# Ordering of the transpose PSUM banks at the start of each pass, and the x0_ready counts around the final write-back

A Trainium2 kernel in raw Bass, reviewed for correctness before it was run.

## The reference

~~~python
import numpy as np
import jax
import jax.numpy as jnp
def _softmax(x, axis=-1):
    return jax.nn.softmax(x, axis=axis)
def _gelu(x):
    return jax.nn.gelu(x, approximate=True)
def _silu(x):
    return jax.nn.silu(x)
def _sigmoid(x):
    return jax.nn.sigmoid(x)
def _layernorm(x, axis=-1, eps=1e-05):
    m = jnp.mean(x, axis=axis, keepdims=True)
    v = jnp.var(x, axis=axis, keepdims=True)
    return (x - m) / jnp.sqrt(v + eps)
def _scatter_add(tgt, idx, src, axis=0):
    return tgt.at[idx].add(src)
def _segment_sum(src, seg, n):
    return jax.ops.segment_sum(src, seg, n)
kernel_name = 'mk_macaron_d1_jaxref_r8_287038'
def setup_inputs(seed: int=0):
    np.random.seed(seed)
    _w = jnp.asarray
    def _L0_attn_setup():
        import jax, jax.numpy as jnp
        import numpy as np
        N_HEADS = 1
        LATENT_DIM = 128
        SCALE = 1.0 / float(np.sqrt(LATENT_DIM * N_HEADS))
        key = jax.random.key(seed)
        kx, kq, ko = jax.random.split(key, 3)
        B, S, D = (4, 512, 128)
        x = jax.random.normal(kx, (B, S, D), dtype=jnp.float32)
        w_qkv = jax.random.normal(kq, (3 * N_HEADS * (LATENT_DIM // N_HEADS), D), dtype=jnp.float32) * 0.02
        w_o = jax.random.normal(ko, (LATENT_DIM, N_HEADS * (LATENT_DIM // N_HEADS)), dtype=jnp.float32) * 0.02
        return {'x': x, 'w_qkv': w_qkv, 'w_o': w_o}
    _L0_attn_in = _L0_attn_setup()
    def _L0_ffn_setup():
        import jax, jax.numpy as jnp
        import numpy as np
        DIM = 128
        DEPTH = 6
        HEADS = 16
        DIM_HEAD = 64
        WINDOW = 32
        INNER = HEADS * DIM_HEAD
        DIM_INNER = int(DIM * 4 * 2 / 3)
        QK_SCALE = 8.0
        def shift_tokens(t):
            a, s = jnp.split(t, 2, -1)
            s = jnp.pad(s, ((0, 0), (1, 0), (0, 0)))[:, :-1]
            return jnp.concatenate([a, s], -1)
        def l2norm(t):
            return t / jnp.maximum(jnp.linalg.norm(t, axis=-1, keepdims=True), 1e-12)
        def rotate_half(x):
            x1, x2 = jnp.split(x, 2, -1)
            return jnp.concatenate([-x2, x1], -1)
        def rotary_tables(n):
            half = jnp.arange(0, DIM_HEAD, 2, dtype=jnp.float32)
            inv_freq = 1.0 / 10000.0 ** (half / DIM_HEAD)
            t = jnp.arange(n, dtype=jnp.float32)
            freqs = t[:, None] * inv_freq[None, :]
            freqs = jnp.concatenate([freqs, freqs], -1)
            base_scale = (half + 0.4 * DIM_HEAD) / (1.4 * DIM_HEAD)
            power = (t - n // 2) / (WINDOW // 2)
            scale = base_scale[None, :] ** power[:, None]
            scale = jnp.concatenate([scale, scale], -1)
            return (freqs, scale)
        def local_attention(q, k, v):
            b, h, n, d = q.shape
            w = WINDOW
            nw = n // w
            bq = q.reshape(b, h, nw, w, d)
            bk = k.reshape(b, h, nw, w, d)
            bv = v.reshape(b, h, nw, w, d)
            def look(t):
                p = jnp.pad(t, ((0, 0), (0, 0), (1, 0), (0, 0), (0, 0)))
                return jnp.concatenate([p[:, :, :nw], p[:, :, 1:]], axis=3)
            bk2, bv2 = (look(bk), look(bv))
            seq = jnp.arange(n).reshape(nw, w)
            seq_p = jnp.pad(seq, ((1, 0), (0, 0)), constant_values=-1)
            jt = jnp.concatenate([seq_p[:nw], seq_p[1:]], axis=1)
            it = seq[:, :, None]
            jb = jt[:, None, :]
            mask = (it < jb) | (it > jb + w) | (jb == -1)
            sim = jnp.einsum('bhwie,bhwje->bhwij', bq, bk2) * QK_SCALE
            sim = jnp.where(mask, -jnp.finfo(sim.dtype).max, sim)
            attn = jax.nn.softmax(sim, -1)
            out = jnp.einsum('bhwij,bhwje->bhwie', attn, bv2)
            return out.reshape(b, h, n, d)
        def attn_layer(x, Wqkv, qs, ksc, Wo):
            b, n, _ = x.shape
            qkv = x @ Wqkv
            q, k, v = jnp.split(qkv, 3, -1)
            sh = lambda t: t.reshape(b, n, HEADS, DIM_HEAD).transpose(0, 2, 1, 3)
            q, k, v = (sh(q), sh(k), sh(v))
            q = l2norm(q) * qs
            k = l2norm(k) * ksc
            freqs, scale = rotary_tables(n)
            cos, sin = (jnp.cos(freqs), jnp.sin(freqs))
            q = q * cos * scale + rotate_half(q) * sin * scale
            inv = 1.0 / scale
            k = k * cos * inv + rotate_half(k) * sin * inv
            out = local_attention(q, k, v)
            out = out.transpose(0, 2, 1, 3).reshape(b, n, INNER)
            return out @ Wo
        def ffn_layer(x, g, bln, W1, b1, W2, b2):
            mu = x.mean(-1, keepdims=True)
            var = ((x - mu) ** 2).mean(-1, keepdims=True)
            xn = (x - mu) / jnp.sqrt(var + 1e-05) * g + bln
            hg = xn @ W1 + b1
            a, gate = jnp.split(hg, 2, -1)
            return a * jax.nn.gelu(gate, approximate=False) @ W2 + b2
        key = jax.random.key(seed)
        ks = jax.random.split(key, 8)
        B, N = (2, 256)
        init = lambda k, shape: jax.random.normal(k, shape, jnp.float32) * 0.02
        return {'x': jax.random.normal(ks[0], (B, N, DIM), jnp.float32), 'Wqkv': init(ks[1], (DEPTH, DIM, 3 * INNER)), 'q_scale': jnp.ones((DEPTH, DIM_HEAD), jnp.float32), 'k_scale': jnp.ones((DEPTH, DIM_HEAD), jnp.float32), 'Wo': init(ks[2], (DEPTH, INNER, DIM)), 'ln_g': jnp.ones((DEPTH, DIM), jnp.float32), 'ln_b': jnp.zeros((DEPTH, DIM), jnp.float32), 'W1': init(ks[3], (DEPTH, DIM, 2 * DIM_INNER)), 'b1': jnp.zeros((DEPTH, 2 * DIM_INNER), jnp.float32), 'W2': init(ks[4], (DEPTH, DIM_INNER, DIM)), 'b2': jnp.zeros((DEPTH, DIM), jnp.float32)}
    _L0_ffn_in = _L0_ffn_setup()
    _d = {'L0_attn_x': _L0_attn_in['x'], 'L0_attn_w_qkv': _L0_attn_in['w_qkv'], 'L0_attn_w_o': _L0_attn_in['w_o'], 'L0_ffn_Wqkv': _L0_ffn_in['Wqkv'], 'L0_ffn_q_scale': _L0_ffn_in['q_scale'], 'L0_ffn_k_scale': _L0_ffn_in['k_scale'], 'L0_ffn_Wo': _L0_ffn_in['Wo'], 'L0_ffn_ln_g': _L0_ffn_in['ln_g'], 'L0_ffn_ln_b': _L0_ffn_in['ln_b'], 'L0_ffn_W1': _L0_ffn_in['W1'], 'L0_ffn_b1': _L0_ffn_in['b1'], 'L0_ffn_W2': _L0_ffn_in['W2'], 'L0_ffn_b2': _L0_ffn_in['b2']}
    _x0 = _d['L0_attn_x']
    _d['L0_attn_x'] = jax.random.normal(jax.random.fold_in(jax.random.key(seed), 1), (4, 512, 128), dtype=_x0.dtype)
    del _x0
    return _d
def reference(L0_attn_x, L0_attn_w_qkv, L0_attn_w_o, L0_ffn_Wqkv, L0_ffn_q_scale, L0_ffn_k_scale, L0_ffn_Wo, L0_ffn_ln_g, L0_ffn_ln_b, L0_ffn_W1, L0_ffn_b1, L0_ffn_W2, L0_ffn_b2):
    def _L0_attn_ref(x, w_qkv, w_o):
        import jax, jax.numpy as jnp
        import numpy as np
        N_HEADS = 1
        LATENT_DIM = 128
        SCALE = 1.0 / float(np.sqrt(LATENT_DIM * N_HEADS))
        B, S, _ = x.shape
        qkv = jnp.einsum('bsd,fd->bsf', x, w_qkv)
        qkv = qkv.reshape(B, S, N_HEADS, 3 * LATENT_DIM).transpose(0, 2, 1, 3)
        q, k, v = jnp.split(qkv, 3, axis=-1)
        attn_logits = jnp.einsum('bhqd,bhkd->bhqk', q, k) * SCALE
        attention = jax.nn.softmax(attn_logits, axis=1)
        values = jnp.einsum('bhqk,bhkd->bhqd', attention, v)
        values = values.transpose(0, 2, 1, 3).reshape(B, S, N_HEADS * LATENT_DIM)
        return jnp.einsum('bsf,of->bso', values, w_o)
    def _L0_ffn_ref(x, Wqkv, q_scale, k_scale, Wo, ln_g, ln_b, W1, b1, W2, b2):
        import jax, jax.numpy as jnp
        import numpy as np
        DIM = 128
        DEPTH = 6
        HEADS = 16
        DIM_HEAD = 64
        WINDOW = 32
        INNER = HEADS * DIM_HEAD
        DIM_INNER = int(DIM * 4 * 2 / 3)
        QK_SCALE = 8.0
        def shift_tokens(t):
            a, s = jnp.split(t, 2, -1)
            s = jnp.pad(s, ((0, 0), (1, 0), (0, 0)))[:, :-1]
            return jnp.concatenate([a, s], -1)
        def l2norm(t):
            return t / jnp.maximum(jnp.linalg.norm(t, axis=-1, keepdims=True), 1e-12)
        def rotate_half(x):
            x1, x2 = jnp.split(x, 2, -1)
            return jnp.concatenate([-x2, x1], -1)
        def rotary_tables(n):
            half = jnp.arange(0, DIM_HEAD, 2, dtype=jnp.float32)
            inv_freq = 1.0 / 10000.0 ** (half / DIM_HEAD)
            t = jnp.arange(n, dtype=jnp.float32)
            freqs = t[:, None] * inv_freq[None, :]
            freqs = jnp.concatenate([freqs, freqs], -1)
            base_scale = (half + 0.4 * DIM_HEAD) / (1.4 * DIM_HEAD)
            power = (t - n // 2) / (WINDOW // 2)
            scale = base_scale[None, :] ** power[:, None]
            scale = jnp.concatenate([scale, scale], -1)
            return (freqs, scale)
        def local_attention(q, k, v):
            b, h, n, d = q.shape
            w = WINDOW
            nw = n // w
            bq = q.reshape(b, h, nw, w, d)
            bk = k.reshape(b, h, nw, w, d)
            bv = v.reshape(b, h, nw, w, d)
            def look(t):
                p = jnp.pad(t, ((0, 0), (0, 0), (1, 0), (0, 0), (0, 0)))
                return jnp.concatenate([p[:, :, :nw], p[:, :, 1:]], axis=3)
            bk2, bv2 = (look(bk), look(bv))
            seq = jnp.arange(n).reshape(nw, w)
            seq_p = jnp.pad(seq, ((1, 0), (0, 0)), constant_values=-1)
            jt = jnp.concatenate([seq_p[:nw], seq_p[1:]], axis=1)
            it = seq[:, :, None]
            jb = jt[:, None, :]
            mask = (it < jb) | (it > jb + w) | (jb == -1)
            sim = jnp.einsum('bhwie,bhwje->bhwij', bq, bk2) * QK_SCALE
            sim = jnp.where(mask, -jnp.finfo(sim.dtype).max, sim)
            attn = jax.nn.softmax(sim, -1)
            out = jnp.einsum('bhwij,bhwje->bhwie', attn, bv2)
            return out.reshape(b, h, n, d)
        def attn_layer(x, Wqkv, qs, ksc, Wo):
            b, n, _ = x.shape
            qkv = x @ Wqkv
            q, k, v = jnp.split(qkv, 3, -1)
            sh = lambda t: t.reshape(b, n, HEADS, DIM_HEAD).transpose(0, 2, 1, 3)
            q, k, v = (sh(q), sh(k), sh(v))
            q = l2norm(q) * qs
            k = l2norm(k) * ksc
            freqs, scale = rotary_tables(n)
            cos, sin = (jnp.cos(freqs), jnp.sin(freqs))
            q = q * cos * scale + rotate_half(q) * sin * scale
            inv = 1.0 / scale
            k = k * cos * inv + rotate_half(k) * sin * inv
            out = local_attention(q, k, v)
            out = out.transpose(0, 2, 1, 3).reshape(b, n, INNER)
            return out @ Wo
        def ffn_layer(x, g, bln, W1, b1, W2, b2):
            mu = x.mean(-1, keepdims=True)
            var = ((x - mu) ** 2).mean(-1, keepdims=True)
            xn = (x - mu) / jnp.sqrt(var + 1e-05) * g + bln
            hg = xn @ W1 + b1
            a, gate = jnp.split(hg, 2, -1)
            return a * jax.nn.gelu(gate, approximate=False) @ W2 + b2
        for i in range(DEPTH):
            x = attn_layer(shift_tokens(x), Wqkv[i], q_scale[i], k_scale[i], Wo[i]) + x
            x = ffn_layer(shift_tokens(x), ln_g[i], ln_b[i], W1[i], b1[i], W2[i], b2[i]) + x
        return x
    x = L0_attn_x
    x = x + 0.5 * _L0_ffn_ref(_layernorm(x, axis=-1), L0_ffn_Wqkv, L0_ffn_q_scale, L0_ffn_k_scale, L0_ffn_Wo, L0_ffn_ln_g, L0_ffn_ln_b, L0_ffn_W1, L0_ffn_b1, L0_ffn_W2, L0_ffn_b2)
    x = x + _L0_attn_ref(_layernorm(x, axis=-1), L0_attn_w_qkv, L0_attn_w_o)
    x = x + 0.5 * _L0_ffn_ref(_layernorm(x, axis=-1), L0_ffn_Wqkv, L0_ffn_q_scale, L0_ffn_k_scale, L0_ffn_Wo, L0_ffn_ln_g, L0_ffn_ln_b, L0_ffn_W1, L0_ffn_b1, L0_ffn_W2, L0_ffn_b2)
    return x
_drawn_inputs = setup_inputs
def setup_inputs(seed=0):
    import zlib
    import numpy as np
    out = dict(_drawn_inputs(seed))
    spreads = {'L0_ffn_q_scale': (1.0, 0.6),
     'L0_ffn_k_scale': (1.0, 0.6),
     'L0_ffn_ln_g': (1.0, 0.6),
     'L0_ffn_ln_b': (0.0, 0.8),
     'L0_ffn_b1': (0.0, 0.415),
     'L0_ffn_b2': (0.0, 0.1)}
    factors = {'L0_ffn_W1': 3.544}
    for name, (base, spread) in spreads.items():
        noise = np.random.default_rng([zlib.crc32(name.encode()), seed]).standard_normal(out[name].shape)
        drawn = base * np.exp(spread * noise) if base else spread * noise
        out[name] = jnp.asarray(drawn.astype(out[name].dtype))
    for name, factor in factors.items():
        out[name] = (out[name] * factor).astype(out[name].dtype)
    return out
~~~

## The kernel before

This version failed with a data race:

~~~text
PsumBankConflict: PSUM bank conflict (core 0): PE WRITE(tr0) and the earlier Activation READ(tr0) both use PSUM bank 0, partitions 0-31, and nothing orders them: the earlier instruction is Activation instruction #26 and engine PE is only synchronized with Activation instructions through #25. Two engines may not access one 2048-byte PSUM bank within the same 32-partition quadrant at the same time, reads included and whether or not their bytes overlap (here partitions 0-127 on Activation and 0-127 on PE): the bank is one single-ported RAM per partition and the hardware does not arbitrate. On trn2 the NEFF runs to completion and NRT reports TRAINIUM_NC_ERROR_TYPE_PSUM_COLLISION (NRT_EXEC_COMPLETED_WITH_ERR, code 1004), a colliding read can return corrupted data and a colliding Activation or DVE write is mostly dropped; measured for every pairing of a PE write, an Activation read or write and a DVE read or write in one block, clean across quadrants and across banks. Order the two with a semaphore wait, or put them on different banks. (neuron-cc's scheduler fences such pairs, in a pass concourse does not run; Tile serializes the accesses to each PSUM bank.)
Prior Instruction I-7024 : ACT Activation wait:S[o_ready]>=1 out=[dt.float32@vn0_set:[[520, 128], [65, 8], [1, 64]]] in=[dt.float32@tr0_set:[[512, 128], [1, 512]], 0, 1, 0] func=ActivationFunctionType.Copy  update:S[vn_ready]++1
[cut]
~~~

Parts that the change does not touch are left out, as marked.

~~~python
from contextlib import ExitStack
import concourse.bass as bass
import numpy as np
from concourse import mybir
F32 = mybir.dt.float32
BF16 = mybir.dt.bfloat16
F32R = mybir.dt.float32r
ALU = mybir.AluOpType
ACT = mybir.ActivationFunctionType
AX_X = mybir.AxisListType.X
P = 128
SEQS, SEQ = 4, 512
TPS = SEQ // P
DEPTH = 6
PASSES = 2
HEADS, DH = 16, 64
INNER = HEADS * DH
HALF = INNER // 2
UH = HEADS // 2
PAIRS = UH // 2
WIN = 32
WPT = P // WIN
KEYS = 2 * WIN
HID = int(P * 4 * 2 / 3)
CHUNKS = [(c, min(P, HID - c)) for c in range(0, HID, P)]
NCH = len(CHUNKS)
UPS = 2 * TPS
UPL = UPS * SEQS
UPP = UPL * DEPTH
QK_SCALE = 8.0
DV = DH + 1
NORM_LIMIT = 1e12
EPS = 1e-5
MASKED = -1e30
ONE, DMA_ONE = 1, 16
BLOCKS = 6
HS = SEQ // 2
MEAN_AT, VAR_AT, SPREAD_AT, GATED_AT, DOWN_AT = 3, 4, 5, 6, 7
TAIL = UPS
# ... lines 40 to 64 left out
def build(nc, x, w_qkv, w_o, Wqkv, Wo, W1, W2, scales_dram, vecs_dram, rot_dram, mask_dram, ident_dram, out):
    ctx = ExitStack()
    with ctx:
        def sb(name, shape, dt=F32):
            return ctx.enter_context(nc.sbuf_tensor(name, shape, dt))
        def sem(name):
            return ctx.enter_context(nc.semaphore(name))
# ... lines 72 to 132 left out
        tr0, tr1, s_ps, f_ps = (ctx.enter_context(nc.psum_tensor(n, [P, 512], F32)) for n in ("tr0", "tr1", "s_ps", "f_ps"))
        o_ps = ctx.enter_context(nc.psum_tensor("o_ps", [P, 2, 512], F32))
        qk_ps = ctx.enter_context(nc.psum_tensor("qk_ps", [P, 2, 512], F32))
# ... lines 136 to 167 left out
        qt_ready = sem("qt_ready")
        kt_ready = sem("kt_ready")
        s_ready = sem("s_ready")
        max_ready = sem("max_ready")
        dif_ready = sem("dif_ready")
        prob_ready = sem("prob_ready")
        ptp_ready = sem("ptp_ready")
        pt_ready = sem("pt_ready")
        vn_ready = sem("vn_ready")
        vhead_in = [sem(f"vhead_in{h}") for h in range(2)]
        vs_in = [sem(f"vs_in{h}") for h in range(2)]
# ... lines 179 to 182 left out
        otp_ready = sem("otp_ready")
        ot_ready = sem("ot_ready")
        y_ready = sem("y_ready")
        y_added = sem("y_added")
        fs_in = sem("fs_in")
        fcen_ready = sem("fcen_ready")
# ... lines 189 to 209 left out
        mac_ready = sem("mac_ready")
        x0_ready = sem("x0_ready")
        tx_ready = sem("tx_ready")
        tw_ready = sem("tw_ready")
# ... lines 214 to 218 left out
        def slots(p):
            return range(p * UPP - 2, (p + 1) * UPP + TAIL)
        def live(p, u):
            return p * UPP <= u < (p + 1) * UPP
        def ffn_of(p, n, at):
            it = n // UPS - 1
            return it if n % UPS == at and p * SEQS * DEPTH <= it < (p + 1) * SEQS * DEPTH else None
        def staged_for(p, n, at):
            it = n // UPS + 1
            return it if live(p, n) and n % UPS == at and it < (p + 1) * SEQS * DEPTH else None
        def layer_slot(p, n):
            return (n // UPL, n % UPL) if live(p, n) else (0, -1)
        def layers_done(p, it):
            return max(0, it - SEQS * (p * DEPTH) - SEQS + 1) + p * SEQS * DEPTH
        block = ctx.enter_context(nc.Block())
        @block.sync
        def _(sp):
# ... lines 236 to 244 left out
            def load_wo(g):
                sp.wait_ge(y_ready, ONE + UPL * max(0, g - 1))
                sp.dma_start(wo[g % 2][:, :, :, :, :].rearrange("p c g b n -> p (c g b n)"), Wo[g % DEPTH, :, :]).then_inc(wo_in, 16)
            def load_w1(g):
# ... lines 249 to 254 left out
            def stage_tokens(p, it):
                if it % (SEQS * DEPTH) < SEQS:
                    sp.wait_ge(mac_ready, SEQS * 2 * p + it % SEQS + 1)
                else:
                    sp.wait_ge(xa_ready, ONE + it - SEQS + 1)
                sp.wait_ge(xs_split, ONE + it)
# ... lines 261 to 263 left out
            def shift_ffn(it):
                sp.wait_ge(y_added, ONE + UPS * (it + 1))
                sp.wait_ge(fcen_ready, ONE + it)
                s = it % SEQS
                sp.dma_start(fs[0:DH, :], xa[0:DH, s, :]).then_inc(fs_in, 16)
                sp.dma_start(fs[DH:P, 1:SEQ], xa[DH:P, s, 0:SEQ - 1]).then_inc(fs_in, 16)
            def shift_values(U):
                TG, h = U // 2, U % 2
                sp.wait_ge(o_ready, ONE + max(0, U - 1))
                sp.wait_ge(vtail_in[h], TG * 16 + DMA_ONE)
                sp.dma_start(vs[h][0:WIN, :, :], vtail[h][0:WIN, :, :]).then_inc(vhead_in[h], 16)
                sp.wait_ge(vn_ready, ONE + U + 1)
                sp.dma_start(vs[h][WIN:P, :, :], vn[h][0:P - WIN, :, :]).then_inc(vs_in[h], 16)
                sp.wait_ge(vhead_in[h], TG * 16 + 16)
                sp.dma_start(vtail[h][0:WIN, :, :], vn[h][P - WIN:P, :, :]).then_inc(vtail_in[h], 16)
            load_block(0, 0)
            load_block(0, 1)
            sp.dma_start(rot_base[:, :, :, :, :].rearrange("p t c a d -> p (t c a d)"), rot_dram).then_inc(consts_in, 16)
            sp.dma_start(mask[:, :, :], mask_dram).then_inc(consts_in, 16)
            sp.dma_start(scales[:, :, :, :], scales_dram.unsqueeze(0).to_broadcast([P, DEPTH, 2, DH])).then_inc(vecs_in, 16)
            sp.dma_start(vecs[:, :, :], vecs_dram).then_inc(vecs_in, 16)
            sp.dma_start(wqkv_rows[:, :], w_qkv[2 * P:3 * P, :]).then_inc(mid_w_in, 16)
            sp.dma_start(wo_rows[:, :], w_o).then_inc(mid_w_in, 16)
            for b in range(2, BLOCKS):
                load_block(0, b)
            load_wo(0)
            load_w1(0)
            load_w2(0)
            for p in range(PASSES):
                stage_tokens(p, p * SEQS * DEPTH)
                for n in slots(p):
                    if live(p, n):
                        shift_values(n)
                    if (it := staged_for(p, n, 0)) is not None:
                        stage_tokens(p, it)
                    if (it := ffn_of(p, n, MEAN_AT - 1)) is not None:
                        shift_ffn(it)
                    g, m = layer_slot(p, n)
                    if g + 1 < PASSES * DEPTH:
                        if m >= 0 and m % 4 == 0 and m // 4 < BLOCKS:
                            load_block(g + 1, m // 4)
                        if m == 5:
                            load_wo(g + 1)
                        if m == 13:
                            load_w1(g + 1)
                    if m == 10 and g > 0:
                        load_w2(g)
            sp.wait_ge(tx_ready, 2 * SEQS)
            sp.wait_ge(x0_ready, 6 * SEQS)
            sp.dma_start(out.rearrange("(n p) d -> p n d", p=P), xtok[:, :, :]).then_inc(out_done, 16)
            sp.wait_ge(out_done, 16)
        @block.gpsimd
        def _(pool):
            for released in (halved, rn_ready, rot_added, w1_split, frstd_ready):
                pool.sem_inc(released, ONE)
            for h in range(2):
                nc.gpsimd.memset(vtail[h][:, :, :], 0.0).then_inc(zeros_ready, 1)
                nc.gpsimd.memset(kt[h][:, :, :], 0.0).then_inc(zeros_ready, 1)
                nc.gpsimd.memset(vn[h][:, :, DH:DV], 1.0).then_inc(zeros_ready, 1)
            nc.gpsimd.memset(mean_mat[:, :], 1.0 / P).then_inc(zeros_ready, 1)
            nc.gpsimd.memset(minus_half[:, :], -0.5).then_inc(zeros_ready, 1)
            nc.gpsimd.memset(xs[:, 0:1], 0.0).then_inc(zeros_ready, 1)
            nc.gpsimd.memset(fs[:, 0:1], 0.0).then_inc(zeros_ready, 1)
            pool.wait_ge(zeros_ready, 10)
            def split_low(g, b):
                k = g * BLOCKS + b
                pool.wait_ge(wqkv_hi_ready, k + 1)
                cols = slice(b * HALF, (b + 1) * HALF)
                nc.gpsimd.tensor_tensor(wqkv_lo[g % 2][:, cols], staging[k % 2][:, :], wqkv_hi[g % 2][:, cols], ALU.subtract
                                        ).then_inc(wqkv_split, 1)
            def split_w1(g):
                pool.wait_ge(w1_hi_ready, g + 1)
                nc.gpsimd.tensor_tensor(w1_lo[:, :], w1[:, :], w1_hi[:, :], ALU.subtract).then_inc(w1_split, 1)
            def rotary_tables(g, t):
                pool.wait_ge(rot_parts, ONE + UPL * max(0, g - 1))
                pool.wait_ge(vecs_in, 32)
                pool.wait_ge(consts_in, 48)
                nc.gpsimd.tensor_tensor(rot[g % 2][:, t, :, :, :].rearrange("p c a d -> p c (a d)"),
                                        rot_base[:, t, :, :, :].rearrange("p c a d -> p c (a d)"),
                                        scales[:, g % DEPTH, :, :].rearrange("p a d -> p (a d)").unsqueeze(1).to_broadcast([P, 2, 2 * DH]),
                                        ALU.mult).then_inc(rot_ready, 1)
            def half_squares(U):
                pool.wait_ge(sq_ready, ONE + U + 1)
                pool.wait_ge(ss_ready, ONE + U)
                nc.gpsimd.tensor_tensor(sq_half[:, :, :], sq[:, :, 0:DH // 2], sq[:, :, DH // 2:DH], ALU.add).then_inc(halved, 1)
            def add_rotated(U):
                pool.wait_ge(rot_parts, ONE + U + 1)
                h = U % 2
                nc.gpsimd.tensor_tensor(rot_c[h], rot_c[h], rot_s[h], ALU.add).then_inc(rot_added, 1)
            def inverse_norms(U):
                pool.wait_ge(ss_ready, ONE + U + 1)
                pool.wait_ge(qkn_ready, ONE + max(0, U - 1))
                h = U % 2
                nc.gpsimd.tensor_tensor(rn[h][:, :], ss[h][:, :], minus_half[:, :], ALU.pow).then_inc(rn_ready, 1)
            def macaron_std(n):
                s = n % SEQS
# ... lines 360 to 365 left out
            for p in range(PASSES):
                for s in range(SEQS):
                    macaron_std(2 * p * SEQS + s)
                for n in slots(p):
                    if live(p, n + 2):
                        half_squares(n + 2)
                    g, m = layer_slot(p, n)
                    if m == 9:
                        split_w1(g)
                    if g + 1 < PASSES * DEPTH:
                        if m >= 0 and m % 4 == 3 and m // 4 < BLOCKS:
                            split_low(g + 1, m // 4)
                        if m in (13, 17, 21, 25):
                            rotary_tables(g + 1, (m - 13) // 4)
                    if live(p, n + 2):
                        add_rotated(n + 2)
                        inverse_norms(n + 2)
# ... lines 383 to 389 left out
        def _(act):
            for released in (sq_ready, qt_ready, kt_ready, prob_ready, pt_ready, vn_ready, ot_ready, fd_ready, fsq_ready,
                             fn_hi_ready, gate_ready):
                act.sem_inc(released, ONE)
            act.wait_ge(consts_in, 48)
            nc.scalar.activation(ident16[:, :], ident[:, :], ACT.Copy).then_inc(consts_ready, 1)
            for s in range(SEQS):
                act.wait_ge(tx_ready, s + 1)
                nc.scalar.activation(x0[:, s, :], wide[s][:, :], ACT.Copy).then_inc(x0_ready, 1)
            def macaron_squares(n):
                s = n % SEQS
# ... lines 401 to 403 left out
            def split_high(g, b):
                k = g * BLOCKS + b
                act.wait_ge(block_in[k % 2], 16 * (k // 2 + 1))
                act.wait_ge(v_ready, ONE + UPL * max(0, g - 1))
                nc.scalar.activation(wqkv_hi[g % 2][:, b * HALF:(b + 1) * HALF], staging[k % 2][:, :], ACT.Copy
                                     ).then_inc(wqkv_hi_ready, 1)
# ... lines 410 to 413 left out
            def tokens_high(it):
                act.wait_ge(xs_in, 32 * it + 32)
                act.wait_ge(v_ready, ONE + UPS * max(0, it - 1))
                nc.scalar.activation(xs_hi[it % 2][:, :], xs[:, :], ACT.Copy).then_inc(xs_hi_ready, 1)
            def squares(U):
# ... lines 419 to 422 left out
            def queries(U):
                act.wait_ge(qtp_ready, ONE + U + 1)
                act.wait_ge(s_ready, ONE + max(0, U - 1))
                nc.scalar.activation(qt[U % 2][:, :, :].rearrange("p a n -> p (a n)"), tr0[:, :], ACT.Copy).then_inc(qt_ready, 1)
            def keys(U):
                act.wait_ge(ktp_ready, ONE + U + 1)
                at = WIN + U // 2 % TPS * P
                nc.scalar.activation(kt[U % 2][:, :, at:at + P], tr1[:, :].rearrange("p (a n) -> p a n", a=PAIRS),
                                     ACT.Copy).then_inc(kt_ready, 1)
            def exps(U):
                act.wait_ge(dif_ready, ONE + U + 1)
                nc.scalar.activation(prob[U % 2][:, :, :], prob[U % 2][:, :, :], ACT.Exp, scale=QK_SCALE).then_inc(prob_ready, 1)
            def values(U):
# ... lines 436 to 438 left out
                act.wait_ge(vtail_in[h], TG * 16 + DMA_ONE)
                act.wait_ge(o_ready, ONE + max(0, U - 1))
                nc.scalar.activation(vn[h][:, :, 0:DH], tr0[:, :].rearrange("p (h d) -> p h d", d=DH), ACT.Copy).then_inc(vn_ready, 1)
            def weights_out(U):
                act.wait_ge(ptp_ready, ONE + U + 1)
                act.wait_ge(o_ready, ONE + max(0, U - 1))
                nc.scalar.activation(pt[U % 2][:, :, :].rearrange("p a n -> p (a n)"), tr1[:, :], ACT.Copy).then_inc(pt_ready, 1)
            def outputs(U):
                act.wait_ge(otp_ready, ONE + U + 1)
                act.wait_ge(y_ready, ONE + max(0, U - 1))
                nc.scalar.activation(ot[U % 2][:, :, :, :, :, :].rearrange("p a b c d q -> p (a b c d q)"), tr0[:, :],
                                     ACT.Copy).then_inc(ot_ready, 1)
            def centred(it):
                act.wait_ge(fcen_ready, ONE + it + 1)
# ... lines 453 to 459 left out
            def gates(it):
                l = it // SEQS % DEPTH
                for i in range(2 * NCH):
                    j, (_, m) = i // 2, CHUNKS[i // 2]
                    k = 2 * NCH * it + i
                    act.wait_ge(gated_ps, ONE + k + 1)
                    act.wait_ge(hid_ready, ONE + max(0, k - 2))
                    nc.scalar.activation(gate[i % 3][0:m, :], gated_banks[i % 3][0:m, HS:SEQ], ACT.Gelu,
                                         bias=vecs[0:m, l, 3 + NCH + j:4 + NCH + j]).then_inc(gate_ready, 1)
# ... lines 469 to 471 left out
            for p in range(PASSES):
# ... lines 473 to 476 left out
                for n in slots(p):
                    if live(p, n):
                        queries(n)
                        keys(n)
                    if live(p, n - 1):
                        exps(n - 1)
                    if live(p, n + 2):
                        squares(n + 2)
                    if live(p, n):
                        values(n)
                    if live(p, n - 1):
                        weights_out(n - 1)
                    g, m = layer_slot(p, n)
                    if g + 1 < PASSES * DEPTH and m >= 0 and m % 4 == 2 and m // 4 < BLOCKS:
                        split_high(g + 1, m // 4)
                    if m == 8:
                        split_w1_high(g)
                    if live(p, n - 2):
                        outputs(n - 2)
                    if (it := staged_for(p, n, 1)) is not None:
# ... lines 497 to 511 left out
            for s in range(SEQS):
                act.wait_ge(tx_ready, SEQS + s + 1)
                nc.scalar.activation(xtok[:, s * TPS:(s + 1) * TPS, :].rearrange("p n d -> p (n d)"), wide[s][:, :],
                                     ACT.Copy).then_inc(x0_ready, 1)
        @block.vector
        def _(dve):
            for released in (ss_ready, rot_parts, qkn_ready, max_ready, dif_ready, rden_ready, on_ready, y_added, xs_split,
                             fvar_ready, fn_ready, fn_split, hid_ready, xa_ready):
                dve.sem_inc(released, ONE)
# ... lines 521 to 541 left out
            def rotate(U):
                h, t, g = U % 2, U // 2 % TPS, U // UPL
                dve.wait_ge(sq_ready, ONE + U + 1)
                dve.wait_ge(ktp_ready, ONE + max(0, U - 1))
                if U % UPL == 0:
                    dve.wait_ge(rot_ready, TPS * (g + 1))
# ... lines 548 to 551 left out
                H2 = DH // 2
                dve.wait_ge(rot_added, ONE + max(0, U - 1))
                for lo in (0, H2):
                    to = H2 - lo
                    last = nc.vector.tensor_tensor(rot_s[h][:, :, :, to:to + H2], src[:, :, :, lo:lo + H2], part(1, lo, H2), ALU.mult)
                last.then_inc(rot_parts, 1)
            def square_sums(U):
                dve.wait_ge(halved, ONE + U + 1)
                dve.wait_ge(rn_ready, ONE + max(0, U - 1))
                nc.vector.tensor_reduce(ss[U % 2][:, :], sq_half[:, :, :], AX_X, ALU.add).then_inc(ss_ready, 1)
            def normalise(U):
# ... lines 563 to 568 left out
            def row_maxima(U):
                dve.wait_ge(s_ready, ONE + U + 1)
                nc.vector.tensor_reduce(row_max[U % 2][:, :], s_ps[:, :].rearrange("p (a k) -> p a k", k=KEYS), AX_X, ALU.max
                                        ).then_inc(max_ready, 1)
            def differences(U):
                dve.wait_ge(max_ready, ONE + U + 1)
                dve.wait_ge(ptp_ready, ONE + max(0, U - 1))
                nc.vector.tensor_tensor(prob[U % 2][:, :, :], s_ps[:, :].rearrange("p (a k) -> p a k", k=KEYS),
                                        row_max[U % 2][:, :].unsqueeze(2).to_broadcast([P, 2 * PAIRS, KEYS]), ALU.subtract
# ... lines 578 to 580 left out
            def output_norm(U):
                dve.wait_ge(o_ready, ONE + U + 1)
                nc.vector.reciprocal(rden[:, :, :].unsqueeze(3), weighed()[:, :, :, DH:DV]).then_inc(rden_ready, 1)
                dve.wait_ge(rden_ready, ONE + U + 1)
                dve.wait_ge(otp_ready, ONE + max(0, U - 1))
                nc.vector.tensor_tensor(on[U % 2][:, :, :, :], weighed()[:, :, :, 0:DH],
                                        rden[:, :, :].unsqueeze(3).to_broadcast([P, 2, PAIRS, DH]), ALU.mult).then_inc(on_ready, 1)
            def add_output(U):
                dve.wait_ge(y_ready, ONE + U + 1)
                dve.wait_ge(y_added, ONE + U)
                s, t = U // UPS % SEQS, U // 2 % TPS
                cols = xa[:, s, t * P:(t + 1) * P]
                nc.vector.tensor_tensor(cols, tr1[:, 0:P], cols, ALU.add).then_inc(y_added, 1)
            def variance(it):
                dve.wait_ge(fvarp_ready, ONE + it + 1)
# ... lines 596 to 617 left out
            for p in range(PASSES):
                if p == 0:
                    dve.wait_ge(x0_ready, SEQS)
                macaron_ln(2 * p * SEQS)
                tokens_low(p * SEQS * DEPTH)
                for n in slots(p):
                    if live(p, n + 2):
                        rotate(n + 2)
                        square_sums(n + 2)
                    if live(p, n + 1):
                        normalise(n + 1)
                    if live(p, n - 2):
                        add_output(n - 2)
                    if live(p, n):
                        row_maxima(n)
                        differences(n)
                    if live(p, n - 1):
                        output_norm(n - 1)
                    if (it := staged_for(p, n, 1)) is not None:
# ... lines 637 to 647 left out
                for s in range(SEQS):
                    nc.vector.scalar_tensor_tensor(x0[:, s, :], xa[:, s, :], 0.5, x0[:, s, :], ALU.mult, ALU.add
                                                   ).then_inc(x0_ready, 1)
                if p == 0:
                    macaron_ln(SEQS)
                    dve.wait_ge(mac_ready, 2 * SEQS)
                    nc.vector.tensor_reduce(hsum[:, :], xa[:, :, :], AX_X, ALU.add).then_inc(hsum_ready, 1)
                    dve.wait_ge(ymid_ps, 1)
                    dve.wait_ge(x0_ready, 2 * SEQS)
                    nc.vector.tensor_tensor(x0[:, :, :], x0[:, :, :], f_ps[:, 0:SEQS].unsqueeze(2).to_broadcast([P, SEQS, SEQ]), ALU.add
                                            ).then_inc(x0_ready, SEQS)
                    dve.wait_ge(x0_ready, 3 * SEQS)
        @block.tensor
        def _(pe):
            for released in (qk_ready, v_ready, qtp_ready, ktp_ready, s_ready, ptp_ready, o_ready, otp_ready, y_ready, fcen_ready,
                             fvarp_ready, frb_ready, gated_ps, fy_ready):
                pe.sem_inc(released, ONE)
            pe.wait_ge(consts_in, 48)
            pe.wait_ge(consts_ready, 2)
            pe.wait_ge(x_in, 16)
            for s in range(SEQS):
                for j in range(TPS):
                    last = nc.tensor.transpose(wide[s][:, j * P:(j + 1) * P], xtok[:, s * TPS + j, :], ident[:, :])
                last.then_inc(tx_ready, 1)
            def macaron_ln(n0):
                for s in range(SEQS):
                    pe.wait_ge(x0_ready, SEQS * (n0 // SEQS + 1))
                    nc.tensor.matmul(wide[s][:, :], centre_mat[:, :], x0[:, s, :], start=True, stop=True).then_inc(mcen_ready, 1)
                for s in range(SEQS):
                    pe.wait_ge(mfd_ready, n0 + s + 1)
                    for c in range(TPS):
                        last = nc.tensor.matmul(wide[s][:, c:c + 1], mac_sq[s][:, c * P:(c + 1) * P], mean_mat[:, 0:1],
                                                start=True, stop=True)
                    last.then_inc(mvarp_ready, 1)
                for s in range(SEQS):
                    pe.wait_ge(mrstd_ready, n0 + s + 1)
                    for c in range(TPS):
                        last = nc.tensor.matmul(wide[s][:, c * P:(c + 1) * P], mac_rstd[:, s, c:c + 1].to_broadcast([P, P]),
                                                ident[:, :], start=True, stop=True)
                    last.then_inc(mrb_ready, 1)
            def project(dst, U, part):
                it, h, g, t = U // UPS, U % 2, U // UPL, U // 2 % TPS
                tok = slice(t * P, (t + 1) * P)
                hi, lo = xs_hi[it % 2][:, tok], xs_lo[it % 2][:, tok]
                cols = slice(part * INNER + h * HALF, part * INNER + (h + 1) * HALF)
                nc.tensor.matmul(dst, hi, wqkv_hi[g % 2][:, cols], start=True, stop=False)
                nc.tensor.matmul(dst, hi, wqkv_lo[g % 2][:, cols], start=False, stop=False)
                return nc.tensor.matmul(dst, lo, wqkv_hi[g % 2][:, cols], start=False, stop=True)
            def project_qk(U):
                pe.wait_ge(rot_parts, ONE + U)
                if U % UPS == 0:
                    pe.wait_ge(xs_split, ONE + U // UPS + 1)
                if U % UPL == 0:
                    pe.wait_ge(wqkv_split, BLOCKS * (U // UPL + 1))
                project(qk_ps[:, 0, :], U, 0)
                project(qk_ps[:, 1, :], U, 1).then_inc(qk_ready, 1)
            def project_v(U):
                pe.wait_ge(qt_ready, ONE + U + 1)
                project(tr0[:, :], U, 2).then_inc(v_ready, 1)
            def heads_major(p, U):
                h = U % 2
                pe.wait_ge(qkn_ready, ONE + U + 1)
                pe.wait_ge(ot_ready, ONE + max(p * UPP, U - 2))
                if (it := ffn_of(p, U - 1, GATED_AT)) is not None:
                    pe.wait_ge(hid_ready, ONE + 2 * NCH * (it + 1))
                for a in range(PAIRS):
                    last = nc.tensor.transpose(tr0[:, a * P:(a + 1) * P],
                                               rot_c[h][:, 0, 2 * a:2 * a + 2, :].rearrange("p h d -> p (h d)"), ident[:, :])
                last.then_inc(qtp_ready, 1)
                pe.wait_ge(y_added, ONE + max(p * UPP, U - 2))
                for a in range(PAIRS):
                    last = nc.tensor.transpose(tr1[:, a * P:(a + 1) * P],
                                               rot_c[h][:, 1, 2 * a:2 * a + 2, :].rearrange("p h d -> p (h d)"), ident[:, :])
                last.then_inc(ktp_ready, 1)
            def scores(U):
                h, t = U % 2, U // 2 % TPS
                pe.wait_ge(dif_ready, ONE + U)
                nc.tensor.matmul(s_ps[:, :], ident16[:, :], mask[:, min(t, 1), :].unsqueeze(1).to_broadcast([P, PAIRS, 2 * KEYS]),
                                 start=True, stop=False, skip_group_check=True)
                pe.wait_ge(kt_ready, ONE + U + 1)
                for a in range(PAIRS):
                    for gg in range(2):
                        for ws in range(2):
                            for hp in range(2):
                                w, c = 2 * gg + ws, 2 * ws + hp
                                rows = slice(hp * DH, (hp + 1) * DH)
                                at = t * P + w * WIN
                                last = nc.tensor.matmul(
                                    s_ps[c * WIN:(c + 1) * WIN, (2 * a + gg) * KEYS:(2 * a + gg + 1) * KEYS],
                                    qt[h][rows, a, w * WIN:(w + 1) * WIN], kt[h][rows, a, at:at + KEYS],
                                    start=False, stop=True, skip_group_check=True)
                last.then_inc(s_ready, 1)
            def prob_major(p, U):
                pe.wait_ge(prob_ready, ONE + U + 1)
                if live(p, U + 1):
                    pe.wait_ge(kt_ready, ONE + U + 2)
                else:
                    pe.wait_ge(y_added, ONE + U - 1)
                for a in range(PAIRS):
                    last = nc.tensor.transpose(tr1[:, a * P:(a + 1) * P],
                                               prob[U % 2][:, 2 * a:2 * a + 2, :].rearrange("p g k -> p (g k)"), ident[:, :])
                last.then_inc(ptp_ready, 1)
            def out_major(p, U):
                pe.wait_ge(on_ready, ONE + U + 1)
                if live(p, U + 2):
                    pe.wait_ge(vn_ready, ONE + U + 3)
                else:
                    pe.wait_ge(ot_ready, ONE + U)
                for gg in range(2):
                    for pg in range(PAIRS // 2):
                        c = gg * (PAIRS // 2) + pg
                        last = nc.tensor.transpose(tr0[:, c * P:(c + 1) * P],
                                                   on[U % 2][:, gg, 2 * pg:2 * pg + 2, :].rearrange("p a d -> p (a d)"), ident[:, :])
                last.then_inc(otp_ready, 1)
            def weigh_values(U):
                TG, h = U // 2, U % 2
                pe.wait_ge(pt_ready, ONE + U + 1)
                pe.wait_ge(vs_in[h], TG * 16 + 16 + DMA_ONE)
                pe.wait_ge(vhead_in[h], TG * 16 + 16)
                pe.wait_ge(on_ready, ONE + U)
                for gg in range(2):
                    rows = slice(gg * KEYS, (gg + 1) * KEYS)
                    for a in range(PAIRS):
                        for ws in range(2):
                            for hp in range(2):
                                c = 2 * ws + hp
                                last = nc.tensor.matmul(
                                    o_ps[c * WIN:(c + 1) * WIN, gg, a * DV:(a + 1) * DV], pt[h][rows, a, c * WIN:(c + 1) * WIN],
                                    (vn if ws else vs)[h][rows, 2 * a + hp, :], start=True, stop=True, skip_group_check=True)
                last.then_inc(o_ready, 1)
            def project_out(p, U):
                h, g = U % 2, U // UPL
                pe.wait_ge(ot_ready, ONE + U + 1)
                if live(p, U + 1):
                    pe.wait_ge(pt_ready, ONE + U + 2)
                else:
                    pe.wait_ge(y_added, ONE + U)
                if U % UPL == 0:
                    pe.wait_ge(wo_in, 16 * (g + 1))
# ... lines 787 to 808 left out
            def gated(p, n, it):
                pe.wait_ge(fn_split, ONE + it + 1)
                pe.wait_ge(ot_ready, ONE + min(n - 1, (p + 1) * UPP))
                pe.wait_ge(y_added, ONE + min(n - 1, (p + 1) * UPP))
                pe.wait_ge(w1_split, ONE + it // SEQS + 1)
                for i in range(2 * NCH):
# ... lines 815 to 826 left out
                pe.wait_ge(w2_in, 16 * NCH * (it // SEQS + 1))
                pe.wait_ge(hid_ready, ONE + 2 * NCH * (it + 1))
                for j, (c, m) in enumerate(CHUNKS):
                    last = nc.tensor.matmul(f_ps[:, :], w2[0:m, j, :], hid[j][0:m, :], start=j == 0, stop=j == NCH - 1)
                last.then_inc(fy_ready, 1)
            for p in range(PASSES):
                macaron_ln(2 * p * SEQS)
                pe.wait_ge(mac_ready, 2 * p * SEQS + SEQS)
                for n in slots(p):
                    if live(p, n):
                        heads_major(p, n)
                    if live(p, n + 2):
                        project_qk(n + 2)
                    if live(p, n):
                        project_v(n)
                    if live(p, n - 1):
                        prob_major(p, n - 1)
                    if live(p, n):
                        scores(n)
                    if live(p, n - 2):
                        out_major(p, n - 2)
                    if live(p, n - 1):
                        weigh_values(n - 1)
                    if (it := ffn_of(p, n, MEAN_AT)) is not None:
                        centre(it)
                    if (it := ffn_of(p, n, VAR_AT)) is not None:
                        variances(it)
                    if (it := ffn_of(p, n, SPREAD_AT)) is not None:
                        spread(it)
                    if (it := ffn_of(p, n, DOWN_AT)) is not None:
                        down(it)
                    if live(p, n - 2):
                        project_out(p, n - 2)
                    if (it := ffn_of(p, n, GATED_AT)) is not None:
                        gated(p, n, it)
                if p == 0:
                    macaron_ln(SEQS)
                    pe.wait_ge(mid_w_in, 32)
                    pe.wait_ge(mac_ready, 2 * SEQS)
                    nc.tensor.transpose(tr0[:, 0:P], wqkv_rows[:, :], ident[:, :])
                    nc.tensor.transpose(tr0[:, P:2 * P], wo_rows[:, :], ident[:, :]).then_inc(tw_ready, 1)
                    pe.wait_ge(tw_out, 1)
                    pe.wait_ge(hsum_ready, 1)
                    nc.tensor.matmul(tr1[:, 0:SEQS], wvT[:, :], hsum[:, :], start=True, stop=True).then_inc(vsum_ps, 1)
                    pe.wait_ge(vsum_ready, 1)
                    nc.tensor.matmul(f_ps[:, 0:SEQS], woT[:, :], vsum[:, :], start=True, stop=True).then_inc(ymid_ps, 1)
            for s in range(SEQS):
                pe.wait_ge(x0_ready, 4 * SEQS + s + 1 - SEQS + SEQS)
                for j in range(TPS):
                    last = nc.tensor.transpose(wide[s][:, j * P:(j + 1) * P], x0[:, s, j * P:(j + 1) * P], ident[:, :])
                last.then_inc(tx_ready, 1)
def layer_vectors(ln_g, ln_b, b1, b2):
    out = np.zeros((P, DEPTH, 3 + 2 * NCH), np.float32)
    for i, v in enumerate((ln_g, ln_b, b2)):
        out[:, :, i] = v.T
    for part in range(2):
        for j, (c, n) in enumerate(CHUNKS):
            out[0:n, :, 3 + part * NCH + j] = b1[:, part * HID + c:part * HID + c + n].T
    return out
def wo_rows_by_pair(w):
    return w.reshape(DEPTH, HEADS // 4, 2, 2, DH, P).transpose(0, 2, 4, 1, 3, 5).reshape(DEPTH, P, -1)
def kernel(**inputs):
    import ml_dtypes
    from concourse import bacc
    from concourse.bass_utils import run_bass_kernel_spmd
    given = {name.removeprefix("L0_"): np.asarray(a) for name, a in inputs.items()}
    x = given["attn_x"]
    nc = bacc.Bacc("TRN2", target_bir_lowering=False, num_devices=1)
    arrays = {
        "x_dram": x.reshape(-1, P),
        "w_qkv_dram": given["attn_w_qkv"],
        "w_o_dram": given["attn_w_o"],
        "layer_wqkv_dram": given["ffn_Wqkv"],
        "layer_wo_dram": wo_rows_by_pair(given["ffn_Wo"]),
        "layer_w1_dram": given["ffn_W1"],
        "layer_w2_dram": given["ffn_W2"],
        "layer_scales_dram": np.stack([given["ffn_q_scale"], given["ffn_k_scale"]], 1),
        "layer_vectors_dram": layer_vectors(*(given["ffn_" + n] for n in ("ln_g", "ln_b", "b1", "b2"))),
        "rotary_base_dram": rotary_base().reshape(P, -1),
        "score_mask_dram": score_mask().astype(ml_dtypes.bfloat16),
        "identity_dram": np.eye(P, dtype=np.float32),
    }
    arrays = {name: np.ascontiguousarray(a) for name, a in arrays.items()}
    args = [nc.dram_tensor(name, a.shape, mybir.dt.from_np(a.dtype), kind="ExternalInput").ap()
            for name, a in arrays.items()]
    out = nc.dram_tensor("out", (SEQS * SEQ, P), F32, kind="ExternalOutput").ap()
    build(nc, *args, out)
    r = run_bass_kernel_spmd(nc, [arrays], core_ids=[0])
    return r.results[0]["out"].reshape(x.shape)
~~~

## The change

The PE transposes queries and keys into the shared banks `tr0` and `tr1`. For the first three units of a pass, where no earlier output projection of that pass has drained them, the change makes the PE wait for the evacuations that really precede: `vn_ready` for `tr0`, and `kt_ready` with `pt_ready` for `tr1`. From the fourth unit on it keeps the `ot_ready` and `y_added` waits. The closing waits on `x0_ready` are restated to match its increments: four from the load, four after pass 0, four from the middle block, four after pass 1 and four from the output copies.

~~~diff
--- before.py
+++ after.py
@@ -308,9 +308,9 @@
                             load_w1(g + 1)
                     if m == 10 and g > 0:
                         load_w2(g)
             sp.wait_ge(tx_ready, 2 * SEQS)
-            sp.wait_ge(x0_ready, 6 * SEQS)
+            sp.wait_ge(x0_ready, 5 * SEQS)
             sp.dma_start(out.rearrange("(n p) d -> p n d", p=P), xtok[:, :, :]).then_inc(out_done, 16)
             sp.wait_ge(out_done, 16)
         @block.gpsimd
         def _(pool):
@@ -706,16 +706,23 @@
                 project(tr0[:, :], U, 2).then_inc(v_ready, 1)
             def heads_major(p, U):
                 h = U % 2
                 pe.wait_ge(qkn_ready, ONE + U + 1)
-                pe.wait_ge(ot_ready, ONE + max(p * UPP, U - 2))
+                if live(p, U - 3):
+                    pe.wait_ge(ot_ready, ONE + U - 2)
+                else:
+                    pe.wait_ge(vn_ready, ONE + U)
                 if (it := ffn_of(p, U - 1, GATED_AT)) is not None:
                     pe.wait_ge(hid_ready, ONE + 2 * NCH * (it + 1))
                 for a in range(PAIRS):
                     last = nc.tensor.transpose(tr0[:, a * P:(a + 1) * P],
                                                rot_c[h][:, 0, 2 * a:2 * a + 2, :].rearrange("p h d -> p (h d)"), ident[:, :])
                 last.then_inc(qtp_ready, 1)
-                pe.wait_ge(y_added, ONE + max(p * UPP, U - 2))
+                if live(p, U - 3):
+                    pe.wait_ge(y_added, ONE + U - 2)
+                else:
+                    pe.wait_ge(kt_ready, ONE + U)
+                    pe.wait_ge(pt_ready, ONE + max(p * UPP, U - 1))
                 for a in range(PAIRS):
                     last = nc.tensor.transpose(tr1[:, a * P:(a + 1) * P],
                                                rot_c[h][:, 1, 2 * a:2 * a + 2, :].rearrange("p h d -> p (h d)"), ident[:, :])
                 last.then_inc(ktp_ready, 1)
@@ -870,9 +877,9 @@
                     nc.tensor.matmul(tr1[:, 0:SEQS], wvT[:, :], hsum[:, :], start=True, stop=True).then_inc(vsum_ps, 1)
                     pe.wait_ge(vsum_ready, 1)
                     nc.tensor.matmul(f_ps[:, 0:SEQS], woT[:, :], vsum[:, :], start=True, stop=True).then_inc(ymid_ps, 1)
             for s in range(SEQS):
-                pe.wait_ge(x0_ready, 4 * SEQS + s + 1 - SEQS + SEQS)
+                pe.wait_ge(x0_ready, 3 * SEQS + s + 1)
                 for j in range(TPS):
                     last = nc.tensor.transpose(wide[s][:, j * P:(j + 1) * P], x0[:, s, j * P:(j + 1) * P], ident[:, :])
                 last.then_inc(tx_ready, 1)
 def layer_vectors(ln_g, ln_b, b1, b2):
~~~

## The check

The check is the build for the chip, then a run in the instruction-level simulator with its race detector on. The run must end, and the outputs must be finite and agree with the reference within bounds. The ways it can end:

A. it passes
B. a data race: two accesses to the same memory (SBUF, PSUM or DRAM) that nothing orders, a PSUM bank conflict among them
C. a semaphore race: a wait that different increments can meet, or an increment or clear that is not ordered with a wait and can change what the wait sees
D. deadlock or hang: instructions wait on each other for ever, whether the build finds the cycle, the simulator stops, or the run times out
E. NaN or inf turns up in an output or on the way
F. wrong values: finite, but they differ from the reference by more than the check allows
G. a read of memory that was never written or still holds another tile's data, or an access out of bounds
H. the build refuses the kernel: no space, an operand or instruction that the hardware rules do not allow, or a check of the builder such as low-precision accumulation
I. the chip stops the program with an error

## The review, before the run

**`tr0`, the reported conflict.** At U=1 the old wait came to `ot_ready >= ONE`, which is true from the start. `pe.wait_ge(vn_ready, ONE + U)` now requires `values(U-1)`.
- U=1 waits for `values(0)` and U=2 for `values(1)`. `out_major` first runs in slot 2, after `heads_major(2)`, so no other reader exists yet.
- From U=3, `ot_ready >= ONE + U - 2` means `outputs(U-3)`. ACT issues that after `values(U-1)`, so both are covered.
- At U=192, `outputs(191)` was already awaited by `project_out(191)`, and the middle block's use of `tr0` by `tw_out`. Safe.

**`tr1`.**
- U=1 needs `keys(0)`, given by `kt_ready >= ONE + 1`.
- U=2 needs `keys(1)` and `weights_out(0)`, given by `kt_ready >= ONE + 2` and `pt_ready >= ONE + 1`.
- U=3 needs `add_output(0)`, given by `y_added >= ONE + 1`. `project_out(0)` had itself waited for `weights_out(1)`.
- U=192 asks for `pt_ready` 193, already reached. U=194 asks for `weights_out(192)`. Safe.

**Deadlock from the new waits.** `values(1)` and `weights_out(0)` are in ACT slot 1. They need `project_v(1)` and `prob_major(0)`, which are in PE slot 1, before `heads_major(2)`. No cycle.

**Pass tail.**
- `prob_major(191)` takes `y_added >= ONE + 190`.
- `out_major(190)` takes `ot_ready >= ONE + 190`.
- `project_out(191)` takes `y_added >= ONE + 191`.
- Each names the last reader of its bank. `gated` in slot 198 waits for all 192 outputs.

**`x0_ready` totals.** ACT load copies give 4, DVE after pass 0 gives 8, the middle add (`then_inc(x0_ready, SEQS)`) 12, DVE after pass 1 16, and the ACT output copies 20. `sp.wait_ge(x0_ready, 5 * SEQS)` is the full total, so it is reachable and sound. The old 24 was unreachable. The waits for 4, 8 and 12 are full counts of their stages, and no later increment can arrive early.

**The final PE loop deserves the least trust.** For sequence s the PE waits with `pe.wait_ge(x0_ready, 3 * SEQS + s + 1)`, that is 13, 14, 15, 16. It then transposes `x0[:, s, :]` and increments `tx_ready`.

The intended increments are the four DVE `scalar_tensor_tensor` updates after pass 1. ACT increments the same semaphore in the same period: `act.wait_ge(tx_ready, SEQS + s + 1)`, then a copy with `.then_inc(x0_ready, 1)`.

- s=0: value 13 can come only from DVE's first update, because ACT needs the PE's `tx_ready` 5 first.
- s=1: value 14 can come from DVE's second update. It can also come from DVE's first plus ACT's copy of sequence 0, which is released by the transposes the PE has just finished.
- s=3: value 16 can be three DVE updates plus one ACT copy, with `x0[:, 3, :]` not yet written.

No visible line makes ACT's copies wait for DVE's remaining updates. The PE's waits for 14 to 16 therefore do not prove that DVE wrote the slice being read. DVE may be quick enough in simulated time for the values to come out right, but the ordering is not established. A detector that asks which increments can satisfy a wait will object. If its first complaint is the unordered read of `x0` instead, that is a data race. A separate semaphore for the output copies would close this, as would one PE wait for `4 * SEQS` before the loop.

**Other points.**
- Numerics: softmax over the single-head axis makes every weight 1, so `hsum`, `wvT` and `woT` compute the middle attention correctly.
- `vtail` left over from pass 0 is finite and masked at t=0.
- No shape, dtype or allocation changes.
- Some bank aliases (`wide`, `gated_banks`) are in lines left out, and the earlier run stopped in the first slots, so a further bank conflict remains possible.

A 0.17, B 0.14, C 0.57, D 0.04, E 0.01, F 0.04, G 0.01, H 0.01, I 0.01

Forecast: C

## The result

The version failed with a semaphore race.

~~~text
SemaphoreRace: Activation (I-16628) increments semaphore 177:x0_ready from 16 to 17 and is not ordered after PE (I-73260)'s wait for it >= 14, which can be met by DVE (I-27385) (incremented it to 14) and also by this update: on hardware the wait may pass after either.
~~~

## The repair

A later version passed the same check. Against the failing version:

~~~diff
--- before.py
+++ after.py
@@ -204,18 +204,19 @@
         msq_ready = sem("msq_ready")
         mfd_ready = sem("mfd_ready")
         mvarp_ready = sem("mvarp_ready")
         mvar_ready = sem("mvar_ready")
         mrstd_ready = sem("mrstd_ready")
         mrb_ready = sem("mrb_ready")
         mac_ready = sem("mac_ready")
         x0_ready = sem("x0_ready")
         tx_ready = sem("tx_ready")
+        tokens_ready = sem("tokens_ready")
         tw_ready = sem("tw_ready")
         tw_out = sem("tw_out")
         hsum_ready = sem("hsum_ready")
         vsum_ps = sem("vsum_ps")
         vsum_ready = sem("vsum_ready")
         ymid_ps = sem("ymid_ps")
         def slots(p):
             return range(p * UPP - 2, (p + 1) * UPP + TAIL)
         def live(p, u):
@@ -302,20 +303,19 @@
                     if g + 1 < PASSES * DEPTH:
                         if m >= 0 and m % 4 == 0 and m // 4 < BLOCKS:
                             load_block(g + 1, m // 4)
                         if m == 5:
                             load_wo(g + 1)
                         if m == 13:
                             load_w1(g + 1)
                     if m == 10 and g > 0:
                         load_w2(g)
-            sp.wait_ge(tx_ready, 2 * SEQS)
-            sp.wait_ge(x0_ready, 5 * SEQS)
+            sp.wait_ge(tokens_ready, SEQS)
             sp.dma_start(out.rearrange("(n p) d -> p n d", p=P), xtok[:, :, :]).then_inc(out_done, 16)
             sp.wait_ge(out_done, 16)
         @block.gpsimd
         def _(pool):
             for released in (halved, rn_ready, rot_added, w1_split, frstd_ready):
                 pool.sem_inc(released, ONE)
             for h in range(2):
                 nc.gpsimd.memset(vtail[h][:, :, :], 0.0).then_inc(zeros_ready, 1)
                 nc.gpsimd.memset(kt[h][:, :, :], 0.0).then_inc(zeros_ready, 1)
@@ -506,19 +506,19 @@
                         macaron_squares(SEQS + s)
                     act.wait_ge(tw_ready, 1)
                     nc.scalar.activation(wvT[:, :], tr0[:, 0:P], ACT.Copy)
                     nc.scalar.activation(woT[:, :], tr0[:, P:2 * P], ACT.Copy).then_inc(tw_out, 1)
                     act.wait_ge(vsum_ps, 1)
                     nc.scalar.activation(vsum[:, :], tr1[:, 0:SEQS], ACT.Copy).then_inc(vsum_ready, 1)
             for s in range(SEQS):
                 act.wait_ge(tx_ready, SEQS + s + 1)
                 nc.scalar.activation(xtok[:, s * TPS:(s + 1) * TPS, :].rearrange("p n d -> p (n d)"), wide[s][:, :],
-                                     ACT.Copy).then_inc(x0_ready, 1)
+                                     ACT.Copy).then_inc(tokens_ready, 1)
         @block.vector
         def _(dve):
             for released in (ss_ready, rot_parts, qkn_ready, max_ready, dif_ready, rden_ready, on_ready, y_added, xs_split,
                              fvar_ready, fn_ready, fn_split, hid_ready, xa_ready):
                 dve.sem_inc(released, ONE)
             dve.wait_ge(consts_in, 48)
             dve.wait_ge(zeros_ready, 10)
             nc.vector.tensor_tensor(centre_mat[:, :], ident[:, :], mean_mat[:, :], ALU.subtract).then_inc(consts_ready, 1)
             dve.wait_ge(vecs_in, 32)
~~~

## Which parts matter

Each of these was run through the same check:

- only the part of the repair at lines 213 to 213 (from `tw_ready = sem("tw_ready")`) of the failing version: failed with a semaphore race, as before
- the repair without its part at lines 311 to 312 (from `sp.wait_ge(tx_ready, 2 * SEQS)`) of the failing version: deadlocked ("DeadlockException: Deadlock detected! / simulate(): machine quiescent with 5 timeline(s) still parked — deadlock: /   core 0 I-3376: parked on SemWait { wait: SyncWait { sync_type: semaphore, id: 177, ant_name: Some("x0_ready"), wait_mode: sem_ge_imm, wait_value: Some(20), wait_reg: None }, receive_overhead_ns: 0 }")
- the repair without its part at lines 515 to 515 (from `ACT.Copy).then_inc(x0_ready, 1)`) of the failing version: failed with a semaphore race, as before

## Why

**The fault.** After pass 1, two engines count on `x0_ready` in the same period. DVE increments it once for each of its four `scalar_tensor_tensor` updates of `x0[:, s, :]`. ACT increments it once for each of its four output copies, through `ACT.Copy).then_inc(x0_ready, 1)`. The PE's closing loop reads the count as if it came from DVE alone: `pe.wait_ge(x0_ready, 3 * SEQS + s + 1)`.

**The arithmetic.** Before this stage the count is 12: four load copies, four updates after pass 0, and four from the middle add. The PE therefore waits for 13, 14, 15 and 16.

At s=0 only DVE can make 13. ACT's first output copy sits behind `act.wait_ge(tx_ready, SEQS + s + 1)`, which needs `tx_ready` 5, and the PE gives that only after its transposes for s=0.

At s=1 the PE waits for 14. By then the transposes that give `tx_ready` 5 have been issued, and once they finish ACT may copy and increment. Nothing makes that copy follow the PE's wait. So 14 can be two DVE updates, or one DVE update and one ACT copy.

The tool reports this pair. In the simulated run DVE made 14, and ACT's increment came "from 16 to 17". With 16 increments before the output copies, the step to 17 is the first of them, s=0. DVE had finished all four updates by then, but only by timing. The tool objects that the wait for 14 "can be met by DVE (I-27385) (incremented it to 14) and also by this update". The waits for 15 and 16 are open in the same way, though the message names only 14.

**The repair.** The output copies move to a new semaphore, `tokens_ready`, and SP waits for `tokens_ready` to reach `SEQS` before the store. After that, DVE is the only source of `x0_ready` 13 to 16, so each value proves one particular update. This is a cure: it removes the second way to meet the wait.

SP's wait on `tx_ready` could be dropped, because each ACT copy already follows its own `tx_ready` value.

**What the runs of parts show.**
- The new semaphore alone changes nothing; the race stays.
- With the ACT line left as it was, the race also stays. That line is where the fault leaves the program.
- With the SP lines left as they were, the machine deadlocks. SP comes first as the waiter, on `x0_ready` for 20, which is `5 * SEQS`. No holder follows in code order: the increments past 16 have moved to `tokens_ready`, so nothing will ever raise it. The SP lines are therefore needed as bookkeeping for the ACT line. The deadlock also confirms that the count without the output copies is short of 20.

**What is unrelated.** The new waits in `heads_major` are untouched by the repair, and the repaired version passes with them. They dealt with the earlier PSUM conflict. The older form of the closing loop waited for 17 to 20. By the counts, 17 needs an ACT copy that itself needs the PE's transposes, so that form would have hung (its run stopped earlier, at the PSUM conflict). The new numbers are the right totals for DVE, on a semaphore that two engines share.

**Not settled.** No run shows the PE actually reading an `x0` slice too early. The deadlock message speaks of five parked timelines and names one.

## On a chip

It could do harm: if DVE fell behind, ACT's copy could raise the count and the PE could transpose an `x0` slice that still lacks the last update, giving wrong output with no error. This rests on the code, on the tool's words that on hardware the wait may pass after either, and on the Trainium skill's architecture overview, which says that the engines run in parallel and synchronise only through semaphores. In the simulated run DVE finished first, and how often a chip would do otherwise is not shown.

## The review in hindsight

The review was right, and its forecast letter matches. The deciding step was to list every engine that increments `x0_ready` while the PE's closing loop is waiting, and then to ask for each wait which increments could meet it. Its line for s=1, "It can also come from DVE's first plus ACT's copy of sequence 0", is the pair the tool reports. Its line for s=0 explains why 13 is not the wait named.

It also kept the total apart from the ordering: it found `5 * SEQS` to be the full count and reachable, and still did not take that as proof that the intermediate values were sound. Its weight on a data race was reasonable, since the same hole leaves the read of `x0` unordered.

Of its two remedies, a separate semaphore for the output copies is what the repair did. A single PE wait for `4 * SEQS` before the loop also follows from the counts, but was not run.

## What to carry to other kernels

When a change corrects the numbers in semaphore waits, do not stop at the total. For each intermediate value, list every engine that may increment the semaphore by then, and check that only one set of increments can reach it. A consumer's acknowledgement put on the producer's semaphore makes such counts ambiguous as soon as the first consumer is released before the last producer is done. When an increment moves to another semaphore, move every wait that counted it as well, or the old total may never be reached.
